# A change to a kernel

A Trainium2 kernel in Tile for eight cores. Each change is traced through the code before it is run; then its result is given, and at the end why.

## The reference

~~~python
import numpy as np
import jax
import jax.numpy as jnp
def _softmax(x, axis=-1):
    return jax.nn.softmax(x, axis=axis)
def _gelu(x):
    return jax.nn.gelu(x, approximate=True)
def _silu(x):
    return jax.nn.silu(x)
def _sigmoid(x):
    return jax.nn.sigmoid(x)
def _layernorm(x, axis=-1, eps=1e-05):
    m = jnp.mean(x, axis=axis, keepdims=True)
    v = jnp.var(x, axis=axis, keepdims=True)
    return (x - m) / jnp.sqrt(v + eps)
def _scatter_add(tgt, idx, src, axis=0):
    return tgt.at[idx].add(src)
def _segment_sum(src, seg, n):
    return jax.ops.segment_sum(src, seg, n)
kernel_name = 'mk_seq_preln_d1_jaxref_r4_a3904e'
def setup_float32(seed: int=0):
    np.random.seed(seed)
    _w = jnp.asarray
    def _L0_attn_setup():
        import jax, jax.numpy as jnp
        from jax import lax
        import numpy as np
        B, S, D = (4, 512, 256)
        D_INNER, D_STATE, D_CONV = (512, 16, 4)
        def silu(v):
            return v * jax.nn.sigmoid(v)
        key = jax.random.key(0)
        ks = jax.random.split(key, 7)
        return {'x': jax.random.normal(ks[0], (B, S, D), jnp.float32), 'w_in': jax.random.normal(ks[1], (D, 2 * D_INNER), jnp.float32) * 0.02, 'conv_w': jax.random.normal(ks[2], (D_INNER, 1, D_CONV), jnp.float32) * 0.1, 'conv_b': jax.random.normal(ks[3], (D_INNER,), jnp.float32) * 0.01, 'w_B': jax.random.normal(ks[4], (D_INNER, D_STATE), jnp.float32) * 0.02, 'w_C': jax.random.normal(ks[5], (D_STATE, D_INNER), jnp.float32) * 0.02, 'w_out': jax.random.normal(ks[6], (D_INNER, D), jnp.float32) * 0.02}
    _L0_attn_in = _L0_attn_setup()
    def _L0_ffn_setup():
        import jax, jax.numpy as jnp
        import numpy as np
        TOP_K = 2
        key = jax.random.key(0)
        ks = jax.random.split(key, 6)
        B, S, D, E = (8, 1024, 256, 8)
        s = 1.0 / np.sqrt(D)
        return {'x': jax.random.normal(ks[0], (B, S, D), dtype=jnp.float32), 'Wr': jax.random.normal(ks[1], (D, E), dtype=jnp.float32) * s, 'br': jnp.zeros((E,), dtype=jnp.float32), 'W1': jax.random.normal(ks[2], (E, D, D), dtype=jnp.float32) * s, 'b1': jnp.zeros((E, D), dtype=jnp.float32), 'W2': jax.random.normal(ks[3], (E, D, D), dtype=jnp.float32) * s, 'b2': jnp.zeros((E, D), dtype=jnp.float32)}
    _L0_ffn_in = _L0_ffn_setup()
    _d = {'L0_attn_x': _L0_attn_in['x'], 'L0_attn_w_in': _L0_attn_in['w_in'], 'L0_attn_conv_w': _L0_attn_in['conv_w'], 'L0_attn_conv_b': _L0_attn_in['conv_b'], 'L0_attn_w_B': _L0_attn_in['w_B'], 'L0_attn_w_C': _L0_attn_in['w_C'], 'L0_attn_w_out': _L0_attn_in['w_out'], 'L0_ffn_Wr': _L0_ffn_in['Wr'], 'L0_ffn_br': _L0_ffn_in['br'], 'L0_ffn_W1': _L0_ffn_in['W1'], 'L0_ffn_b1': _L0_ffn_in['b1'], 'L0_ffn_W2': _L0_ffn_in['W2'], 'L0_ffn_b2': _L0_ffn_in['b2']}
    _x0 = _d['L0_attn_x']
    _d['L0_attn_x'] = jax.random.normal(jax.random.fold_in(jax.random.key(0), 1), (8, 1024, 256), dtype=_x0.dtype)
    del _x0
    return _d
def reference_float32(L0_attn_x, L0_attn_w_in, L0_attn_conv_w, L0_attn_conv_b, L0_attn_w_B, L0_attn_w_C, L0_attn_w_out, L0_ffn_Wr, L0_ffn_br, L0_ffn_W1, L0_ffn_b1, L0_ffn_W2, L0_ffn_b2):
    def _L0_attn_ref(x, w_in, conv_w, conv_b, w_B, w_C, w_out):
        import jax, jax.numpy as jnp
        from jax import lax
        import numpy as np
        B, S, D = (4, 512, 256)
        D_INNER, D_STATE, D_CONV = (512, 16, 4)
        def silu(v):
            return v * jax.nn.sigmoid(v)
        d_inner = conv_w.shape[0]
        d_conv = conv_w.shape[2]
        xz = x @ w_in
        xp, z = jnp.split(xz, 2, axis=-1)
        xc = lax.conv_general_dilated(xp.transpose(0, 2, 1), conv_w, window_strides=(1,), padding=[(d_conv - 1, 0)], dimension_numbers=('NCH', 'OIH', 'NCH'), feature_group_count=d_inner)
        xc = (xc + conv_b[None, :, None]).transpose(0, 2, 1)
        xc = silu(xc)
        h0 = jnp.zeros((xc.shape[0], w_B.shape[1]), xc.dtype)
        def step(h, xt):
            h = h * 0.9 + 0.1 * (xt @ w_B)
            return (h, h @ w_C)
        _, ys = lax.scan(step, h0, xc.transpose(1, 0, 2))
        y = ys.transpose(1, 0, 2) * silu(z)
        return y @ w_out
    def _L0_ffn_ref(x, Wr, br, W1, b1, W2, b2):
        import jax, jax.numpy as jnp
        import numpy as np
        TOP_K = 2
        k = TOP_K
        scores0 = x[:, 0, :] @ Wr + br
        _, idx = jax.lax.top_k(scores0, k)
        W1g, b1g = (W1[idx], b1[idx])
        W2g, b2g = (W2[idx], b2[idx])
        h = jnp.einsum('bsd,bkde->bkse', x, W1g) + b1g[:, :, None, :]
        h = jax.nn.gelu(h, approximate=False)
        o = jnp.einsum('bkse,bkef->bksf', h, W2g) + b2g[:, :, None, :]
        return jnp.sum(o, axis=1) / k
    x = L0_attn_x
    x = x + _L0_attn_ref(_layernorm(x, axis=-1), L0_attn_w_in, L0_attn_conv_w, L0_attn_conv_b, L0_attn_w_B, L0_attn_w_C, L0_attn_w_out)
    x = x + _L0_ffn_ref(_layernorm(x, axis=-1), L0_ffn_Wr, L0_ffn_br, L0_ffn_W1, L0_ffn_b1, L0_ffn_W2, L0_ffn_b2)
    return x
_drawn_inputs = setup_float32
def setup_float32(seed=0):
    import zlib
    import numpy as np
    out = dict(_drawn_inputs(seed))
    spreads = {'L0_ffn_br': (0.0, 0.1), 'L0_ffn_b1': (0.0, 0.8), 'L0_ffn_b2': (0.0, 2.0)}
    factors = {'L0_attn_w_in': 8.0,
     'L0_attn_conv_w': 8.0,
     'L0_attn_conv_b': 8.0,
     'L0_attn_w_B': 8.0,
     'L0_attn_w_C': 8.0,
     'L0_attn_w_out': 8.0,
     'L0_ffn_Wr': 3.65,
     'L0_ffn_W1': 3.131,
     'L0_ffn_W2': 2.772}
    for name, (base, spread) in spreads.items():
        noise = np.random.default_rng([zlib.crc32(name.encode()), seed]).standard_normal(out[name].shape)
        drawn = base * np.exp(spread * noise) if base else spread * noise
        out[name] = jnp.asarray(drawn.astype(out[name].dtype))
    for name, factor in factors.items():
        out[name] = (out[name] * factor).astype(out[name].dtype)
    return out
def setup_inputs():
    return {k: jnp.asarray(v).astype(jnp.bfloat16) for k, v in setup_float32(0).items()}
def reference(**inputs):
    out = reference_float32(**{k: v.astype(jnp.float32) for k, v in inputs.items()})
    return jax.tree.map(lambda v: v.astype(jnp.bfloat16), out)
~~~

## The kernel

This version passes the check below.

~~~python
import numpy as np
import concourse.bass as bass
from concourse import mybir
from concourse.libnrt import (
    PhysicalAddress,
    get_dma_mask_from_physical,
    logical_to_physical_core_id,
)
F32 = mybir.dt.float32
BF = mybir.dt.bfloat16
U32 = mybir.dt.uint32
ALU = mybir.AluOpType
ACT = mybir.ActivationFunctionType
ENG = mybir.EngineType
S, D, DI, NS, NE = 1024, 256, 512, 16, 8
EPS = 1e-5
def input_shard_spec():
    return {"L0_attn_x": (("core_a", "core_b", "hbm"), None, None)}
def kernel(tc, ins, outs):
    nc = tc.nc
    x, w_in = ins["L0_attn_x"], ins["L0_attn_w_in"]
    conv_w, conv_b = ins["L0_attn_conv_w"], ins["L0_attn_conv_b"]
    w_B, w_C, w_out = ins["L0_attn_w_B"], ins["L0_attn_w_C"], ins["L0_attn_w_out"]
    Wr, br = ins["L0_ffn_Wr"], ins["L0_ffn_br"]
    W1, b1, W2, b2 = (ins["L0_ffn_" + n] for n in ("W1", "b1", "W2", "b2"))
    out = outs[0]
    ident_d = nc.inline_tensor(
        np.concatenate([np.eye(128), np.tile(np.eye(32), (4, 1))], axis=1).astype(np.float32),
        name="ident_tbl",
    )
    with (
        tc.tile_pool(name="const", bufs=1) as cp,
        tc.tile_pool(name="work", bufs=1) as wp,
        tc.tile_pool(name="small", bufs=2) as sp,
        tc.tile_pool(name="ps", bufs=8, space=bass.MemoryType.PSUM) as pp,
    ):
        def psum(dt=F32, n=512):
            return pp.tile([128, n], dt, name="ps", tag="ps")
        xs = [cp.tile([128, 2, D], BF, name=f"x{g}") for g in range(4)]
        xv = x[0].rearrange("(g p j) d -> g p j d", g=4, p=128)
        wi = cp.tile([128, 2, 2 * DI], BF, name="wi")
        wiv = w_in.rearrange("(k p) n -> p k n", p=128)
        nc.sync.dma_start(out=xs[0][:], in_=xv[0])
        nc.scalar.dma_start(out=xs[1][:], in_=xv[1])
        nc.sync.dma_start(out=wi[:, :, 0:DI], in_=wiv[:, :, 0:DI])
        nc.scalar.dma_start(out=wi[:, :, DI:], in_=wiv[:, :, DI:])
        nc.sync.dma_start(out=xs[2][:], in_=xv[2])
        nc.sync.dma_start(out=xs[3][:], in_=xv[3])
        ident_f = cp.tile([128, 160], F32, name="ident_f")
        nc.gpsimd.dma_start(out=ident_f[:], in_=ident_d[:])
        cw = cp.tile([128, 4, 4], BF, name="cw")
        nc.gpsimd.dma_start(out=cw[:], in_=conv_w.rearrange("(m p) o k -> p m (o k)", p=128))
        cb = cp.tile([128, 4], BF, name="cb")
        wB = cp.tile([128, 4, 32], BF, name="wB")
        nc.vector.memset(wB[:], 0.0)
        for m in range(4):
            ps_ = slice(32 * m, 32 * m + 32)
            nc.gpsimd.dma_start(
                out=cb[ps_, :],
                in_=conv_b[128 * m : 128 * m + 128].rearrange("(g i) -> i g", g=4),
                allow_slow_non_contiguous=True,
            )
            nc.gpsimd.dma_start(
                out=wB[ps_, :, 0:NS],
                in_=w_B[128 * m : 128 * m + 128, :].rearrange("(g i) s -> i g s", g=4),
            )
        wC = cp.tile([128, DI], BF, name="wC")
        nc.vector.memset(wC[:], 0.0)
        for q in range(4):
            nc.sync.dma_start(out=wC[32 * q : 32 * q + NS, :], in_=w_C[:, :])
        wo = cp.tile([128, 4, D], BF, name="wo")
        nc.sync.dma_start(out=wo[:], in_=w_out.rearrange("(m p) d -> p m d", p=128))
        wr = cp.tile([128, 2, NE], BF, name="wr")
        nc.sync.dma_start(out=wr[:], in_=Wr.rearrange("(k p) e -> p k e", p=128))
        brs = cp.tile([1, NE], BF, name="brs")
        nc.sync.dma_start(out=brs[:], in_=br[None, :])
        ident = cp.tile([128, 128], BF, name="ident")
        nc.vector.tensor_copy(ident[:], ident_f[:, 0:128])
        m32 = cp.tile([128, 32], BF, name="m32")
        nc.vector.tensor_copy(m32[:], ident_f[:, 128:160])
        cwf = cp.tile([128, 4, 4], F32, name="cwf")
        nc.vector.tensor_copy(cwf[:], cw[:])
        cbf = cp.tile([128, 4], F32, name="cbf")
        nc.vector.tensor_copy(cbf[:], cb[:])
        dg = cp.tile([128, 16, 32], BF, name="dg")
        for i in range(16):
            nc.vector.tensor_scalar(
                out=dg[:, i, :], in0=m32[:], scalar1=cwf[:, i // 4, i % 4 : i % 4 + 1],
                scalar2=None, op0=ALU.mult,
            )
        nhalf = cp.tile([128, 2], F32, name="nhalf")
        nc.vector.memset(nhalf[:], -0.5)
        decay = cp.tile([128, 512], F32, name="decay")
        nc.vector.memset(decay[:], 0.9)
        xnT = wp.tile([128, 2, S], BF, name="xnT")
        x1nT = wp.tile([128, 2, S], BF, name="x1nT")
        xpT = wp.tile([128, 4, S + 3], BF, name="xpT")
        nc.vector.memset(xpT[:, :, 0:3], 0.0)
        h = [wp.tile([128, 512], BF, name=f"h{i}") for i in range(2)]
        x1 = [wp.tile([128, 2, D], BF, name=f"x1_{g}") for g in range(4)]
        x1b = [wp.tile([128, 2, D], BF, name=f"x1b_{g}") for g in range(4)]
        w1s = wp.tile([128, 2, 2, D], BF, name="w1s")
        w2s = wp.tile([128, 2, 2, D], BF, name="w2s")
        b1s = wp.tile([128, 2, 2], BF, name="b1s")
        b2s = wp.tile([128, 2, D], BF, name="b2s")
        b2h = wp.tile([128, D], F32, name="b2h")
        mine = [wp.tile([128, 2, D], BF, name=f"mine{g}") for g in range(4)]
        recv = [wp.tile([128, 8, 2 * D], BF, name=f"recv{g}") for g in range(4)]
        def layernorm_T(src, dst, g):
            st = sp.tile([128, 2, 6], F32, name="st")
            mv = sp.tile([128, 2, 2], F32, name="mv")
            for j in range(2):
                nc.vector.bn_stats(out=st[:, j, :], in_=src[:, j, :])
            for j in range(2):
                nc.vector.bn_aggr(out=mv[:, j, :], in_=st[:, j, :])
            ve = sp.tile([128, 2], F32, name="ve")
            nc.vector.tensor_scalar(out=ve[:], in0=mv[:, :, 1], scalar1=EPS, scalar2=None, op0=ALU.add)
            rs = sp.tile([128, 2], F32, name="rs")
            nc.gpsimd.tensor_tensor(out=rs[:], in0=ve[:], in1=nhalf[:], op=ALU.pow)
            xn = sp.tile([128, 2, D], BF, name="xn")
            for j in range(2):
                nc.vector.tensor_scalar(
                    out=xn[:, j, :], in0=src[:, j, :], scalar1=mv[:, j, 0:1],
                    scalar2=rs[:, j : j + 1], op0=ALU.subtract, op1=ALU.mult,
                )
            pt = psum(BF, 1024)
            ptv = pt[:, 0:512].rearrange("p (k j c) -> p k j c", k=2, j=2)
            for j in range(2):
                for k in range(2):
                    nc.tensor.transpose(ptv[:, k, j, :], xn[:, j, 128 * k : 128 * k + 128], ident[:])
            for k in range(2):
                nc.vector.tensor_copy(
                    dst[:, k, 256 * g : 256 * g + 256].rearrange("p (c j) -> p c j", j=2),
                    ptv[:, k].rearrange("p j c -> p c j"),
                )
        def stage1(hf):
            for g in (2 * hf, 2 * hf + 1):
                layernorm_T(xs[g], xnT, g)
            t0 = 512 * hf
            sz = sp.tile([128, 4, 512], BF, name="sz")
            for m in range(4):
                ps = psum()
                for k in range(2):
                    nc.tensor.matmul(ps[:], wi[:, k, 128 * m : 128 * m + 128],
                                     xnT[:, k, t0 : t0 + 512], start=k == 0, stop=k == 1)
                nc.vector.tensor_copy(xpT[:, m, 3 + t0 : 3 + t0 + 512], ps[:])
            for m in range(4):
                ps = psum()
                for k in range(2):
                    nc.tensor.matmul(ps[:], wi[:, k, DI + 128 * m : DI + 128 * m + 128],
                                     xnT[:, k, t0 : t0 + 512], start=k == 0, stop=k == 1)
                nc.scalar.activation(sz[:, m, :], ps[:], ACT.Silu)
            cps = [psum() for _ in range(4)]
            for kk in range(4):
                for g in range(4):
                    for m in range(4):
                        r = slice(32 * g, 32 * g + 32)
                        nc.tensor.matmul(
                            cps[g][32 * m : 32 * m + 32, :], dg[r, 4 * m + kk, :],
                            xpT[r, m, t0 + kk : t0 + kk + 512], start=kk == 0, stop=kk == 3,
                        )
            xc = sp.tile([128, 4, 512], BF, name="xc")
            for g in range(4):
                nc.scalar.activation(xc[:, g, :], cps[g][:], ACT.Silu, bias=cbf[:, g : g + 1])
            ups = psum()
            for g in range(4):
                nc.tensor.matmul(ups[32 * g : 32 * g + 32, :], wB[:, g, :], xc[:, g, :], start=True, stop=True)
            nc.vector.tensor_tensor_scan(
                out=h[hf][:], data0=decay[:], data1=ups[:],
                initial=0.0 if hf == 0 else h[0][:, 511:512], op0=ALU.mult, op1=ALU.add,
            )
            yT = sp.tile([128, 4, 512], BF, name="yT")
            for m in range(4):
                ps = psum()
                nc.tensor.matmul(ps[:], wC[:, 128 * m : 128 * m + 128], h[hf][:], start=True, stop=True)
                nc.vector.scalar_tensor_tensor(
                    out=yT[:, m, :], in0=ps[:], scalar=0.1, in1=sz[:, m, :], op0=ALU.mult, op1=ALU.mult
                )
            for g in (2 * hf, 2 * hf + 1):
                ps = psum()
                for j in range(2):
                    for m in range(4):
                        yv = yT[:, m, 256 * (g % 2) : 256 * (g % 2) + 256].rearrange("p (c j) -> p j c", j=2)
                        nc.tensor.matmul(ps[:, 256 * j : 256 * j + 256], yv[:, j, :], wo[:, m, :],
                                         start=m == 0, stop=m == 3)
                nc.vector.tensor_tensor(
                    out=x1[g][:].rearrange("p j d -> p (j d)"), in0=ps[:],
                    in1=xs[g][:].rearrange("p j d -> p (j d)"), op=ALU.add,
                )
                layernorm_T(x1[g], x1nT, g)
        def route():
            ps = psum()
            for k in range(2):
                nc.tensor.matmul(ps[0:1, 0:NE], x1nT[:, k, 0:1], wr[:, k, :], start=k == 0, stop=k == 1)
            sc = sp.tile([1, NE], F32, name="sc")
            nc.vector.tensor_tensor(out=sc[:], in0=ps[0:1, 0:NE], in1=brs[:], op=ALU.add)
            mx = sp.tile([1, 8], F32, name="mx")
            ix = sp.tile([1, 8], U32, name="ix")
            nc.vector.max_with_indices(mx[:], ix[:], sc[:])
            for e in range(2):
                r = nc.sync.value_load(ix[0:1, e : e + 1], min_val=0, max_val=NE - 1)
                nc.sync.dma_start(out=w1s[:, e], in_=W1[bass.ds(r, 1)].rearrange("o (k p) n -> p (o k) n", p=128))
                nc.sync.dma_start(out=b1s[:, e], in_=b1[bass.ds(r, 1)].rearrange("o (m p) -> p (o m)", p=128),
                                  allow_slow_non_contiguous=True)
            for e in range(2):
                r = nc.gpsimd.value_load(ix[0:1, e : e + 1], min_val=0, max_val=NE - 1)
                nc.gpsimd.dma_start(out=w2s[:, e], in_=W2[bass.ds(r, 1)].rearrange("o (k p) n -> p (o k) n", p=128))
                nc.gpsimd.dma_start(out=b2s[:, e], in_=b2[bass.ds(r, 1)].to_broadcast([128, D]))
            nc.vector.tensor_tensor(out=b2h[:], in0=b2s[:, 0], in1=b2s[:, 1], op=ALU.add)
            nc.vector.tensor_scalar(out=b2h[:], in0=b2h[:], scalar1=0.5, scalar2=None, op0=ALU.mult)
        def stage2(hf, tcc):
            t0 = 512 * hf
            hT = sp.tile([128, 2, 2, 512], BF, name="hT")
            b1f = sp.tile([128, 2, 2], F32, name="b1f")
            nc.vector.tensor_copy(b1f[:], b1s[:])
            for e in range(2):
                for m in range(2):
                    ps = psum()
                    for k in range(2):
                        nc.tensor.matmul(ps[:], w1s[:, e, k, 128 * m : 128 * m + 128],
                                         x1nT[:, k, t0 : t0 + 512], start=k == 0, stop=k == 1)
                    nc.scalar.activation(hT[:, e, m, :], ps[:], ACT.Gelu, bias=b1f[:, e, m : m + 1])
            for g in (2 * hf, 2 * hf + 1):
                for j in range(2):
                    nc.gpsimd.tensor_tensor(out=x1b[g][:, j, :], in0=x1[g][:, j, :], in1=b2h[:], op=ALU.add)
                ps = psum()
                for j in range(2):
                    for e in range(2):
                        for k in range(2):
                            hv = hT[:, e, k, 256 * (g % 2) : 256 * (g % 2) + 256].rearrange("p (c j) -> p j c", j=2)
                            nc.tensor.matmul(ps[:, 256 * j : 256 * j + 256], hv[:, j, :], w2s[:, e, k, :],
                                             start=(e, k) == (0, 0), stop=(e, k) == (1, 1))
                nc.vector.scalar_tensor_tensor(
                    out=mine[g][:].rearrange("p j d -> p (j d)"), in0=ps[:], scalar=0.5,
                    in1=x1b[g][:].rearrange("p j d -> p (j d)"), op0=ALU.mult, op1=ALU.add,
                )
                send(g, tcc)
        ov = out.rearrange("b (g p j) d -> g p b (j d)", g=4, p=128)
        def send(g, tcc):
            mv_ = mine[g][:].rearrange("p j d -> p (j d)")
            for arm in tc.SwitchCoreId([ENG.Pool, ENG.SP], n=128):
                rank = arm.logical % 8
                root = logical_to_physical_core_id(arm.logical - rank, arm.node_id_4)
                pa = PhysicalAddress.from_phys(root, node_id=arm.pa.node_id)
                if rank:
                    tcc.remote_dma(
                        recv[g][:, rank, :], mv_, remote_sem=tcc.sems[g],
                        pid=pa.pnc, routing_id=pa.rid,
                        dma_engine_mask=get_dma_mask_from_physical(arm.pa.phys, root),
                    )
                else:
                    tcc.wait_entry_barrier(synchronizes=[])
                    total = 0
                    for r in range(1, 8):
                        src = logical_to_physical_core_id(arm.logical + r, arm.node_id_4)
                        total += get_dma_mask_from_physical(src, root).bit_count()
                    tcc.wait_inc(tcc.sems[g], total, acquire=[recv[g][:]])
                    nc.sync.dma_start(out=ov[g][:, 0, :], in_=mv_)
                    nc.sync.dma_start(out=ov[g][:, 1:8, :], in_=recv[g][:, 1:8, :])
        stage1(0)
        route()
        stage1(1)
        with tc.collective(replica_groups=[list(range(8))], shared_outs=[r[:] for r in recv], sems=4) as tcc:
            stage2(0, tcc)
            stage2(1, tcc)
~~~

## The check

Each version is built for the chip and then run in the instruction-level simulator with its race detector on. The run must end, and the outputs must be finite and agree with the reference within bounds. A version can fail by a data race, a semaphore race, a deadlock, NaN or inf, wrong values, a read of memory that it has not written, or a refusal by the build. The simulator fills memory that was never written with NaN and refuses most reads of bytes that still belong to an earlier tile. Tile gives a tile its slot at its first write; tiles of one tag take their slots in the order in which the code first writes them, while other ready work may be reordered; a deadlock over slots is found when the kernel is built.

## Change 1, to the kernel above

~~~diff
--- before.py
+++ after.py
@@ -1,4 +1,3 @@
-import numpy as np
 import concourse.bass as bass
 from concourse import mybir
 from concourse.libnrt import (
@@ -6,14 +5,19 @@
     get_dma_mask_from_physical,
     logical_to_physical_core_id,
 )
+from concourse.masks import make_identity
 F32 = mybir.dt.float32
+I32 = mybir.dt.int32
 BF = mybir.dt.bfloat16
 U32 = mybir.dt.uint32
 ALU = mybir.AluOpType
 ACT = mybir.ActivationFunctionType
+AX = mybir.AxisListType
 ENG = mybir.EngineType
 S, D, DI, NS, NE = 1024, 256, 512, 16, 8
 EPS = 1e-5
+RSQRT_SEED = 0x5F3759DF
+CHUNKS = [(0, 1), (2, 3)]
 def input_shard_spec():
     return {"L0_attn_x": (("core_a", "core_b", "hbm"), None, None)}
 def kernel(tc, ins, outs):
@@ -24,174 +28,234 @@
     Wr, br = ins["L0_ffn_Wr"], ins["L0_ffn_br"]
     W1, b1, W2, b2 = (ins["L0_ffn_" + n] for n in ("W1", "b1", "W2", "b2"))
     out = outs[0]
-    ident_d = nc.inline_tensor(
-        np.concatenate([np.eye(128), np.tile(np.eye(32), (4, 1))], axis=1).astype(np.float32),
-        name="ident_tbl",
-    )
+    chunk_of = {g: c for c, gs in enumerate(CHUNKS) for g in gs}
+    NC = len(CHUNKS)
+    width = [256 * len(gs) for gs in CHUNKS]
     with (
         tc.tile_pool(name="const", bufs=1) as cp,
-        tc.tile_pool(name="work", bufs=1) as wp,
-        tc.tile_pool(name="small", bufs=2) as sp,
+        tc.tile_pool(name="small", bufs=4) as sp,
         tc.tile_pool(name="ps", bufs=8, space=bass.MemoryType.PSUM) as pp,
     ):
         def psum(dt=F32, n=512):
             return pp.tile([128, n], dt, name="ps", tag="ps")
-        xs = [cp.tile([128, 2, D], BF, name=f"x{g}") for g in range(4)]
+        def ctile(shape, dt, name):
+            return cp.tile(shape, dt, name=name)
+        recv = [ctile([128, 8, 2 * D], BF, f"recv{g}") for g in range(4)]
+        xs = [ctile([128, 2, D], BF, f"x{g}") for g in range(4)]
+        wi = [ctile([128, 2, DI], BF, f"wi{i}") for i in range(2)]
+        cw = ctile([128, 4, 4], BF, "cw")
+        cb16 = ctile([16, 32], BF, "cb16")
+        wB = ctile([128, 4, 32], BF, "wB")
+        wC = ctile([128, DI], BF, "wC")
+        wo = ctile([128, 4, D], BF, "wo")
+        wr = ctile([128, 2, NE], BF, "wr")
+        brs = ctile([1, NE], BF, "brs")
+        ident = ctile([128, 128], BF, "ident")
+        m32 = ctile([128, 32], BF, "m32")
+        cbf = ctile([128, 4], F32, "cbf")
+        dg = ctile([128, 16, 32], BF, "dg")
+        nhalf = ctile([128, 2], F32, "nhalf")
+        decay = ctile([128, 512], F32, "decay")
+        warm = ctile([128, 512], BF, "warm")
+        ones = ctile([128, 128], BF, "ones")
+        xnT = [ctile([128, 2, w], BF, f"xnT{c}") for c, w in enumerate(width)]
+        x1nT = [ctile([128, 2, w], BF, f"x1nT{c}") for c, w in enumerate(width)]
+        xpT = [[ctile([128, w + 3], BF, f"xpT{c}_{m}") for m in range(4)] for c, w in enumerate(width)]
+        sz = [[ctile([128, w], BF, f"sz{c}_{m}") for m in range(4)] for c, w in enumerate(width)]
+        xc = [[ctile([128, w], BF, f"xc{c}_{m}") for m in range(4)] for c, w in enumerate(width)]
+        yT = [[ctile([128, 256], BF, f"yT{g}_{m}") for m in range(4)] for g in range(4)]
+        hT = [[ctile([128, w], BF, f"hT{c}_{i}") for i in range(4)] for c, w in enumerate(width)]
+        h = [ctile([128, w], BF, f"h{c}") for c, w in enumerate(width)]
+        x1 = [ctile([128, 2, D], BF, f"x1_{g}") for g in range(4)]
+        mine = [ctile([128, 2, D], BF, f"mine{g}") for g in range(4)]
+        w1s = [ctile([128, 2, D], BF, f"w1s{e}") for e in range(2)]
+        w2s = [ctile([128, 2, D], BF, f"w2s{e}") for e in range(2)]
+        b12 = ctile([128, 2 * D], BF, "b12")
+        b1f = ctile([128, 2, 2], F32, "b1f")
+        st = [ctile([128, 2, 6], F32, f"st{i}") for i in range(8)]
+        mv = [ctile([128, 2, 2], F32, f"mv{i}") for i in range(8)]
+        rs = [ctile([128, 2], F32, f"rs{i}") for i in range(8)]
+        xn = [ctile([128, 2, D], BF, f"xn{i}") for i in range(8)]
+        cps, sbank, ups = {}, {}, {}
         xv = x[0].rearrange("(g p j) d -> g p j d", g=4, p=128)
-        wi = cp.tile([128, 2, 2 * DI], BF, name="wi")
         wiv = w_in.rearrange("(k p) n -> p k n", p=128)
-        nc.sync.dma_start(out=xs[0][:], in_=xv[0])
-        nc.scalar.dma_start(out=xs[1][:], in_=xv[1])
-        nc.sync.dma_start(out=wi[:, :, 0:DI], in_=wiv[:, :, 0:DI])
-        nc.scalar.dma_start(out=wi[:, :, DI:], in_=wiv[:, :, DI:])
-        nc.sync.dma_start(out=xs[2][:], in_=xv[2])
-        nc.sync.dma_start(out=xs[3][:], in_=xv[3])
-        ident_f = cp.tile([128, 160], F32, name="ident_f")
-        nc.gpsimd.dma_start(out=ident_f[:], in_=ident_d[:])
-        cw = cp.tile([128, 4, 4], BF, name="cw")
-        nc.gpsimd.dma_start(out=cw[:], in_=conv_w.rearrange("(m p) o k -> p m (o k)", p=128))
-        cb = cp.tile([128, 4], BF, name="cb")
-        wB = cp.tile([128, 4, 32], BF, name="wB")
-        nc.vector.memset(wB[:], 0.0)
-        for m in range(4):
-            ps_ = slice(32 * m, 32 * m + 32)
-            nc.gpsimd.dma_start(
-                out=cb[ps_, :],
-                in_=conv_b[128 * m : 128 * m + 128].rearrange("(g i) -> i g", g=4),
-                allow_slow_non_contiguous=True,
+        def loads():
+            nc.sync.dma_start(out=xs[0][:], in_=xv[0])
+            nc.scalar.dma_start(out=xs[1][:], in_=xv[1])
+            nc.sync.dma_start(out=wi[0][:], in_=wiv[:, :, 0:DI])
+            nc.scalar.dma_start(out=wi[1][:], in_=wiv[:, :, DI:])
+            nc.sync.dma_start(out=cw[:], in_=conv_w.rearrange("(m p) o k -> p m (o k)", p=128))
+            nc.sync.dma_start(out=xs[2][:], in_=xv[2])
+            nc.sync.dma_start(out=xs[3][:], in_=xv[3])
+            nc.sync.dma_start(out=cb16[:], in_=conv_b.rearrange("(r i) -> r i", i=32))
+            for m in range(4):
+                nc.sync.dma_start(
+                    out=wB[32 * m : 32 * m + 32, :, 0:NS],
+                    in_=w_B[128 * m : 128 * m + 128, :].rearrange("(g i) s -> i g s", g=4),
+                )
+            for q in range(4):
+                nc.sync.dma_start(out=wC[32 * q : 32 * q + NS, :], in_=w_C[:, :])
+            nc.sync.dma_start(out=wo[:], in_=w_out.rearrange("(m p) d -> p m d", p=128))
+            nc.sync.dma_start(out=wr[:], in_=Wr.rearrange("(k p) e -> p k e", p=128))
+            nc.sync.dma_start(out=brs[:], in_=br[None, :])
+        def setup():
+            nc.vector.memset(warm[:], 0.0)
+            nc.vector.memset(wB[:], 0.0)
+            nc.vector.memset(nhalf[:], -0.5)
+            nc.vector.memset(wC[:], 0.0)
+            nc.vector.memset(decay[:], 0.9)
+            nc.vector.memset(ones[:], 1.0)
+            nc.vector.memset(b12[:], 0.0)
+            make_identity(nc, ident[:])
+            for m in range(4):
+                nc.vector.memset(xpT[0][m][:, 0:3], 0.0)
+            with nc.allow_low_precision("0/1 mask"):
+                nc.vector.tensor_reduce(
+                    out=m32[:], in_=ident[:].rearrange("p (q c) -> p c q", q=4), axis=AX.X, op=ALU.add
+                )
+        def warmup(n):
+            ps = psum()
+            for _ in range(n):
+                nc.tensor.matmul(ps[:], warm[:, 0:128], warm[:], start=True, stop=True)
+        def diag():
+            nc.gpsimd.tensor_tensor(
+                out=dg[:], in0=m32[:].unsqueeze(1).to_broadcast([128, 16, 32]),
+                in1=cw[:].rearrange("p m k -> p (m k)").unsqueeze(2).to_broadcast([128, 16, 32]),
+                op=ALU.mult,
             )
-            nc.gpsimd.dma_start(
-                out=wB[ps_, :, 0:NS],
-                in_=w_B[128 * m : 128 * m + 128, :].rearrange("(g i) s -> i g s", g=4),
-            )
-        wC = cp.tile([128, DI], BF, name="wC")
-        nc.vector.memset(wC[:], 0.0)
-        for q in range(4):
-            nc.sync.dma_start(out=wC[32 * q : 32 * q + NS, :], in_=w_C[:, :])
-        wo = cp.tile([128, 4, D], BF, name="wo")
-        nc.sync.dma_start(out=wo[:], in_=w_out.rearrange("(m p) d -> p m d", p=128))
-        wr = cp.tile([128, 2, NE], BF, name="wr")
-        nc.sync.dma_start(out=wr[:], in_=Wr.rearrange("(k p) e -> p k e", p=128))
-        brs = cp.tile([1, NE], BF, name="brs")
-        nc.sync.dma_start(out=brs[:], in_=br[None, :])
-        ident = cp.tile([128, 128], BF, name="ident")
-        nc.vector.tensor_copy(ident[:], ident_f[:, 0:128])
-        m32 = cp.tile([128, 32], BF, name="m32")
-        nc.vector.tensor_copy(m32[:], ident_f[:, 128:160])
-        cwf = cp.tile([128, 4, 4], F32, name="cwf")
-        nc.vector.tensor_copy(cwf[:], cw[:])
-        cbf = cp.tile([128, 4], F32, name="cbf")
-        nc.vector.tensor_copy(cbf[:], cb[:])
-        dg = cp.tile([128, 16, 32], BF, name="dg")
-        for i in range(16):
-            nc.vector.tensor_scalar(
-                out=dg[:, i, :], in0=m32[:], scalar1=cwf[:, i // 4, i % 4 : i % 4 + 1],
-                scalar2=None, op0=ALU.mult,
-            )
-        nhalf = cp.tile([128, 2], F32, name="nhalf")
-        nc.vector.memset(nhalf[:], -0.5)
-        decay = cp.tile([128, 512], F32, name="decay")
-        nc.vector.memset(decay[:], 0.9)
-        xnT = wp.tile([128, 2, S], BF, name="xnT")
-        x1nT = wp.tile([128, 2, S], BF, name="x1nT")
-        xpT = wp.tile([128, 4, S + 3], BF, name="xpT")
-        nc.vector.memset(xpT[:, :, 0:3], 0.0)
-        h = [wp.tile([128, 512], BF, name=f"h{i}") for i in range(2)]
-        x1 = [wp.tile([128, 2, D], BF, name=f"x1_{g}") for g in range(4)]
-        x1b = [wp.tile([128, 2, D], BF, name=f"x1b_{g}") for g in range(4)]
-        w1s = wp.tile([128, 2, 2, D], BF, name="w1s")
-        w2s = wp.tile([128, 2, 2, D], BF, name="w2s")
-        b1s = wp.tile([128, 2, 2], BF, name="b1s")
-        b2s = wp.tile([128, 2, D], BF, name="b2s")
-        b2h = wp.tile([128, D], F32, name="b2h")
-        mine = [wp.tile([128, 2, D], BF, name=f"mine{g}") for g in range(4)]
-        recv = [wp.tile([128, 8, 2 * D], BF, name=f"recv{g}") for g in range(4)]
-        def layernorm_T(src, dst, g):
-            st = sp.tile([128, 2, 6], F32, name="st")
-            mv = sp.tile([128, 2, 2], F32, name="mv")
-            for j in range(2):
-                nc.vector.bn_stats(out=st[:, j, :], in_=src[:, j, :])
-            for j in range(2):
-                nc.vector.bn_aggr(out=mv[:, j, :], in_=st[:, j, :])
+        def conv_bias():
+            ps = psum()
+            for m in range(4):
+                nc.tensor.matmul(ps[32 * m : 32 * m + 32, 0:4], cb16[:, :], ident[0:16, 4 * m : 4 * m + 4],
+                                 start=True, stop=True)
+            nc.vector.tensor_copy(cbf[:], ps[:, 0:4])
+        def ln_stats(src, i):
+            for j in range(2):
+                nc.vector.bn_stats(out=st[i][:, j, :], in_=src[:, j, :])
+            for j in range(2):
+                nc.vector.bn_aggr(out=mv[i][:, j, :], in_=st[i][:, j, :])
+        def rstd_pool(i):
             ve = sp.tile([128, 2], F32, name="ve")
-            nc.vector.tensor_scalar(out=ve[:], in0=mv[:, :, 1], scalar1=EPS, scalar2=None, op0=ALU.add)
-            rs = sp.tile([128, 2], F32, name="rs")
-            nc.gpsimd.tensor_tensor(out=rs[:], in0=ve[:], in1=nhalf[:], op=ALU.pow)
-            xn = sp.tile([128, 2, D], BF, name="xn")
+            nc.vector.tensor_scalar(out=ve[:], in0=mv[i][:, :, 1], scalar1=EPS, scalar2=None, op0=ALU.add)
+            nc.gpsimd.tensor_tensor(out=rs[i][:], in0=ve[:], in1=nhalf[:], op=ALU.pow)
+        def rstd_newton(i):
+            ve = sp.tile([128, 2], F32, name="ve")
+            t = sp.tile([128, 2], F32, name="nt")
+            y = rs[i]
+            nc.vector.tensor_scalar(out=ve[:], in0=mv[i][:, :, 1], scalar1=EPS, scalar2=None, op0=ALU.add)
+            nc.vector.tensor_scalar(out=t[:].bitcast(I32), in0=ve[:].bitcast(I32), scalar1=1, scalar2=None,
+                                    op0=ALU.logical_shift_right)
+            nc.vector.tensor_scalar(out=y[:].bitcast(I32), in0=t[:].bitcast(I32), scalar1=-1,
+                                    scalar2=RSQRT_SEED, op0=ALU.mult, op1=ALU.add)
+            for _ in range(3):
+                nc.vector.scalar_tensor_tensor(out=t[:], in0=y[:], scalar=-0.5, in1=y[:], op0=ALU.mult, op1=ALU.mult)
+                nc.vector.tensor_tensor(out=t[:], in0=t[:], in1=ve[:], op=ALU.mult)
+                nc.vector.scalar_tensor_tensor(out=y[:], in0=t[:], scalar=1.5, in1=y[:], op0=ALU.add, op1=ALU.mult)
+        def ln_apply(src, i):
             for j in range(2):
                 nc.vector.tensor_scalar(
-                    out=xn[:, j, :], in0=src[:, j, :], scalar1=mv[:, j, 0:1],
-                    scalar2=rs[:, j : j + 1], op0=ALU.subtract, op1=ALU.mult,
-                )
-            pt = psum(BF, 1024)
-            ptv = pt[:, 0:512].rearrange("p (k j c) -> p k j c", k=2, j=2)
-            for j in range(2):
-                for k in range(2):
-                    nc.tensor.transpose(ptv[:, k, j, :], xn[:, j, 128 * k : 128 * k + 128], ident[:])
+                    out=xn[i][:, j, :], in0=src[:, j, :], scalar1=mv[i][:, j, 0:1],
+                    scalar2=rs[i][:, j : j + 1], op0=ALU.subtract, op1=ALU.mult,
+                )
+        def ln_apply_pool(src, i):
+            nmr = sp.tile([128, 2], F32, name="nmr")
+            nc.vector.scalar_tensor_tensor(out=nmr[:], in0=mv[i][:, :, 0], scalar=-1.0, in1=rs[i][:],
+                                           op0=ALU.mult, op1=ALU.mult)
+            for j in range(2):
+                nc.gpsimd.tensor_scalar(
+                    out=xn[i][:, j, :], in0=src[:, j, :], scalar1=rs[i][:, j : j + 1],
+                    scalar2=nmr[:, j : j + 1], op0=ALU.mult, op1=ALU.add,
+                )
+        def transposes(dst, g, i, engines):
+            off = 256 * CHUNKS[chunk_of[g]].index(g)
             for k in range(2):
-                nc.vector.tensor_copy(
-                    dst[:, k, 256 * g : 256 * g + 256].rearrange("p (c j) -> p c j", j=2),
-                    ptv[:, k].rearrange("p j c -> p c j"),
-                )
-        def stage1(hf):
-            for g in (2 * hf, 2 * hf + 1):
-                layernorm_T(xs[g], xnT, g)
-            t0 = 512 * hf
-            sz = sp.tile([128, 4, 512], BF, name="sz")
+                pt = psum(BF, 1024)
+                for j in range(2):
+                    nc.tensor.transpose(pt[:, 128 * j : 128 * j + 128], xn[i][:, j, 128 * k : 128 * k + 128], ident[:])
+                d_ = dst[chunk_of[g]][:, k, off : off + 256].rearrange("p (c j) -> p c j", j=2)
+                s_ = pt[:, 0:256].rearrange("p (j c) -> p c j", j=2)
+                if engines[k] == "v":
+                    nc.vector.tensor_copy(d_, s_)
+                else:
+                    nc.scalar.copy(d_, s_)
+        def xp(c, engines):
+            w = width[c]
             for m in range(4):
                 ps = psum()
                 for k in range(2):
-                    nc.tensor.matmul(ps[:], wi[:, k, 128 * m : 128 * m + 128],
-                                     xnT[:, k, t0 : t0 + 512], start=k == 0, stop=k == 1)
-                nc.vector.tensor_copy(xpT[:, m, 3 + t0 : 3 + t0 + 512], ps[:])
+                    nc.tensor.matmul(ps[:, 0:w], wi[0][:, k, 128 * m : 128 * m + 128], xnT[c][:, k, :],
+                                     start=k == 0, stop=k == 1)
+                if c:
+                    nc.gpsimd.tensor_copy(xpT[c][m][:, 0:3], xpT[c - 1][m][:, width[c - 1] : width[c - 1] + 3])
+                if engines[m] == "v":
+                    nc.vector.tensor_copy(xpT[c][m][:, 3 : 3 + w], ps[:, 0:w])
+                else:
+                    nc.scalar.copy(xpT[c][m][:, 3 : 3 + w], ps[:, 0:w])
+        def zz(c):
+            w = width[c]
             for m in range(4):
                 ps = psum()
                 for k in range(2):
-                    nc.tensor.matmul(ps[:], wi[:, k, DI + 128 * m : DI + 128 * m + 128],
-                                     xnT[:, k, t0 : t0 + 512], start=k == 0, stop=k == 1)
-                nc.scalar.activation(sz[:, m, :], ps[:], ACT.Silu)
-            cps = [psum() for _ in range(4)]
+                    nc.tensor.matmul(ps[:, 0:w], wi[1][:, k, 128 * m : 128 * m + 128], xnT[c][:, k, :],
+                                     start=k == 0, stop=k == 1)
+                nc.scalar.activation(sz[c][m][:], ps[:, 0:w], ACT.Silu)
+        def conv(c):
+            w = width[c]
+            cps[c] = [psum() for _ in range(4)]
             for kk in range(4):
                 for g in range(4):
                     for m in range(4):
                         r = slice(32 * g, 32 * g + 32)
                         nc.tensor.matmul(
-                            cps[g][32 * m : 32 * m + 32, :], dg[r, 4 * m + kk, :],
-                            xpT[r, m, t0 + kk : t0 + kk + 512], start=kk == 0, stop=kk == 3,
+                            cps[c][g][32 * m : 32 * m + 32, 0:w], dg[r, 4 * m + kk, :],
+                            xpT[c][m][r, kk : kk + w], start=kk == 0, stop=kk == 3,
                         )
-            xc = sp.tile([128, 4, 512], BF, name="xc")
+        def xc_silu(c):
+            w = width[c]
             for g in range(4):
-                nc.scalar.activation(xc[:, g, :], cps[g][:], ACT.Silu, bias=cbf[:, g : g + 1])
-            ups = psum()
+                nc.scalar.activation(xc[c][g][:], cps[c][g][:, 0:w], ACT.Silu, bias=cbf[:, g : g + 1])
+        def bmm(c):
+            w = width[c]
+            ups[c] = psum()
             for g in range(4):
-                nc.tensor.matmul(ups[32 * g : 32 * g + 32, :], wB[:, g, :], xc[:, g, :], start=True, stop=True)
+                nc.tensor.matmul(ups[c][32 * g : 32 * g + 32, 0:w], wB[:, g, :], xc[c][g][:], start=True, stop=True)
+        def scan(c):
+            w = width[c]
             nc.vector.tensor_tensor_scan(
-                out=h[hf][:], data0=decay[:], data1=ups[:],
-                initial=0.0 if hf == 0 else h[0][:, 511:512], op0=ALU.mult, op1=ALU.add,
+                out=h[c][:], data0=decay[:, 0:w], data1=ups[c][:, 0:w],
+                initial=h[c - 1][:, width[c - 1] - 1 : width[c - 1]] if c else 0.0, op0=ALU.mult, op1=ALU.add,
             )
-            yT = sp.tile([128, 4, 512], BF, name="yT")
-            for m in range(4):
-                ps = psum()
-                nc.tensor.matmul(ps[:], wC[:, 128 * m : 128 * m + 128], h[hf][:], start=True, stop=True)
+        def cmm(c):
+            w = width[c]
+            sbank[c] = [psum() for _ in range(4)]
+            for m in range(4):
+                nc.tensor.matmul(sbank[c][m][:, 0:w], wC[:, 128 * m : 128 * m + 128], h[c][:], start=True, stop=True)
+        def gate(c, g):
+            off = 256 * CHUNKS[c].index(g)
+            for m in range(4):
                 nc.vector.scalar_tensor_tensor(
-                    out=yT[:, m, :], in0=ps[:], scalar=0.1, in1=sz[:, m, :], op0=ALU.mult, op1=ALU.mult
-                )
-            for g in (2 * hf, 2 * hf + 1):
-                ps = psum()
-                for j in range(2):
-                    for m in range(4):
-                        yv = yT[:, m, 256 * (g % 2) : 256 * (g % 2) + 256].rearrange("p (c j) -> p j c", j=2)
-                        nc.tensor.matmul(ps[:, 256 * j : 256 * j + 256], yv[:, j, :], wo[:, m, :],
-                                         start=m == 0, stop=m == 3)
-                nc.vector.tensor_tensor(
-                    out=x1[g][:].rearrange("p j d -> p (j d)"), in0=ps[:],
-                    in1=xs[g][:].rearrange("p j d -> p (j d)"), op=ALU.add,
-                )
-                layernorm_T(x1[g], x1nT, g)
+                    out=yT[g][m][:], in0=sbank[c][m][:, off : off + 256], scalar=0.1,
+                    in1=sz[c][m][:, off : off + 256], op0=ALU.mult, op1=ALU.mult,
+                )
+        def outp(g):
+            ps = psum()
+            for j in range(2):
+                for m in range(4):
+                    yv = yT[g][m][:].rearrange("p (c j) -> p j c", j=2)
+                    nc.tensor.matmul(ps[:, 256 * j : 256 * j + 256], yv[:, j, :], wo[:, m, :],
+                                     start=m == 0, stop=m == 3)
+            nc.vector.tensor_tensor(
+                out=x1[g][:].rearrange("p j d -> p (j d)"), in0=ps[:],
+                in1=xs[g][:].rearrange("p j d -> p (j d)"), op=ALU.add,
+            )
+        def ln2(g):
+            ln_stats(x1[g], 4 + g)
+            rstd_newton(4 + g)
+            ln_apply(x1[g], 4 + g)
         def route():
             ps = psum()
             for k in range(2):
-                nc.tensor.matmul(ps[0:1, 0:NE], x1nT[:, k, 0:1], wr[:, k, :], start=k == 0, stop=k == 1)
+                nc.tensor.matmul(ps[0:1, 0:NE], x1nT[0][:, k, 0:1], wr[:, k, :], start=k == 0, stop=k == 1)
             sc = sp.tile([1, NE], F32, name="sc")
             nc.vector.tensor_tensor(out=sc[:], in0=ps[0:1, 0:NE], in1=brs[:], op=ALU.add)
             mx = sp.tile([1, 8], F32, name="mx")
@@ -199,67 +263,122 @@
             nc.vector.max_with_indices(mx[:], ix[:], sc[:])
             for e in range(2):
                 r = nc.sync.value_load(ix[0:1, e : e + 1], min_val=0, max_val=NE - 1)
-                nc.sync.dma_start(out=w1s[:, e], in_=W1[bass.ds(r, 1)].rearrange("o (k p) n -> p (o k) n", p=128))
-                nc.sync.dma_start(out=b1s[:, e], in_=b1[bass.ds(r, 1)].rearrange("o (m p) -> p (o m)", p=128),
-                                  allow_slow_non_contiguous=True)
+                nc.sync.dma_start(out=w1s[e][:], in_=W1[bass.ds(r, 1)].rearrange("o (k p) n -> p (o k) n", p=128))
+                nc.sync.dma_start(out=b12[e : e + 1, 0:D], in_=b1[bass.ds(r, 1)])
             for e in range(2):
                 r = nc.gpsimd.value_load(ix[0:1, e : e + 1], min_val=0, max_val=NE - 1)
-                nc.gpsimd.dma_start(out=w2s[:, e], in_=W2[bass.ds(r, 1)].rearrange("o (k p) n -> p (o k) n", p=128))
-                nc.gpsimd.dma_start(out=b2s[:, e], in_=b2[bass.ds(r, 1)].to_broadcast([128, D]))
-            nc.vector.tensor_tensor(out=b2h[:], in0=b2s[:, 0], in1=b2s[:, 1], op=ALU.add)
-            nc.vector.tensor_scalar(out=b2h[:], in0=b2h[:], scalar1=0.5, scalar2=None, op0=ALU.mult)
-        def stage2(hf, tcc):
-            t0 = 512 * hf
-            hT = sp.tile([128, 2, 2, 512], BF, name="hT")
-            b1f = sp.tile([128, 2, 2], F32, name="b1f")
-            nc.vector.tensor_copy(b1f[:], b1s[:])
+                nc.gpsimd.dma_start(out=w2s[e][:], in_=W2[bass.ds(r, 1)].rearrange("o (k p) n -> p (o k) n", p=128))
+                nc.gpsimd.dma_start(out=b12[e : e + 1, D:], in_=b2[bass.ds(r, 1)])
+        def b1_bias():
+            ps = psum()
+            for m in range(2):
+                nc.tensor.matmul(ps[:, 2 * m : 2 * m + 2], b12[:, 128 * m : 128 * m + 128], ident[:, 0:2],
+                                 start=True, stop=True)
+            nc.vector.tensor_copy(b1f[:].rearrange("p m e -> p (m e)"), ps[:, 0:4])
+        def ffn1(c):
+            w = width[c]
             for e in range(2):
                 for m in range(2):
                     ps = psum()
                     for k in range(2):
-                        nc.tensor.matmul(ps[:], w1s[:, e, k, 128 * m : 128 * m + 128],
-                                         x1nT[:, k, t0 : t0 + 512], start=k == 0, stop=k == 1)
-                    nc.scalar.activation(hT[:, e, m, :], ps[:], ACT.Gelu, bias=b1f[:, e, m : m + 1])
-            for g in (2 * hf, 2 * hf + 1):
-                for j in range(2):
-                    nc.gpsimd.tensor_tensor(out=x1b[g][:, j, :], in0=x1[g][:, j, :], in1=b2h[:], op=ALU.add)
-                ps = psum()
-                for j in range(2):
-                    for e in range(2):
-                        for k in range(2):
-                            hv = hT[:, e, k, 256 * (g % 2) : 256 * (g % 2) + 256].rearrange("p (c j) -> p j c", j=2)
-                            nc.tensor.matmul(ps[:, 256 * j : 256 * j + 256], hv[:, j, :], w2s[:, e, k, :],
-                                             start=(e, k) == (0, 0), stop=(e, k) == (1, 1))
-                nc.vector.scalar_tensor_tensor(
-                    out=mine[g][:].rearrange("p j d -> p (j d)"), in0=ps[:], scalar=0.5,
-                    in1=x1b[g][:].rearrange("p j d -> p (j d)"), op0=ALU.mult, op1=ALU.add,
-                )
-                send(g, tcc)
+                        nc.tensor.matmul(ps[:, 0:w], w1s[e][:, k, 128 * m : 128 * m + 128], x1nT[c][:, k, :],
+                                         start=k == 0, stop=k == 1)
+                    nc.scalar.activation(hT[c][2 * e + m][:], ps[:, 0:w], ACT.Gelu, bias=b1f[:, m, e : e + 1])
+        def ffn2(g):
+            c = chunk_of[g]
+            off = 256 * CHUNKS[c].index(g)
+            ps = psum()
+            for j in range(2):
+                nc.tensor.matmul(ps[:, 256 * j : 256 * j + 256], ones[:], b12[:, D:], start=True, stop=False)
+                for e in range(2):
+                    for k in range(2):
+                        hv = hT[c][2 * e + k][:, off : off + 256].rearrange("p (c j) -> p j c", j=2)
+                        nc.tensor.matmul(ps[:, 256 * j : 256 * j + 256], hv[:, j, :], w2s[e][:, k, :],
+                                         start=False, stop=(e, k) == (1, 1))
+            nc.vector.scalar_tensor_tensor(
+                out=mine[g][:].rearrange("p j d -> p (j d)"), in0=ps[:], scalar=0.5,
+                in1=x1[g][:].rearrange("p j d -> p (j d)"), op0=ALU.mult, op1=ALU.add,
+            )
         ov = out.rearrange("b (g p j) d -> g p b (j d)", g=4, p=128)
-        def send(g, tcc):
-            mv_ = mine[g][:].rearrange("p j d -> p (j d)")
+        def send(gs, tcc):
             for arm in tc.SwitchCoreId([ENG.Pool, ENG.SP], n=128):
                 rank = arm.logical % 8
                 root = logical_to_physical_core_id(arm.logical - rank, arm.node_id_4)
                 pa = PhysicalAddress.from_phys(root, node_id=arm.pa.node_id)
-                if rank:
-                    tcc.remote_dma(
-                        recv[g][:, rank, :], mv_, remote_sem=tcc.sems[g],
-                        pid=pa.pnc, routing_id=pa.rid,
-                        dma_engine_mask=get_dma_mask_from_physical(arm.pa.phys, root),
-                    )
-                else:
+                if not rank:
                     tcc.wait_entry_barrier(synchronizes=[])
-                    total = 0
-                    for r in range(1, 8):
-                        src = logical_to_physical_core_id(arm.logical + r, arm.node_id_4)
-                        total += get_dma_mask_from_physical(src, root).bit_count()
-                    tcc.wait_inc(tcc.sems[g], total, acquire=[recv[g][:]])
-                    nc.sync.dma_start(out=ov[g][:, 0, :], in_=mv_)
-                    nc.sync.dma_start(out=ov[g][:, 1:8, :], in_=recv[g][:, 1:8, :])
-        stage1(0)
-        route()
-        stage1(1)
+                for g in gs:
+                    mv_ = mine[g][:].rearrange("p j d -> p (j d)")
+                    if rank:
+                        tcc.remote_dma(
+                            recv[g][:, rank, :], mv_, remote_sem=tcc.sems[g],
+                            pid=pa.pnc, routing_id=pa.rid,
+                            dma_engine_mask=get_dma_mask_from_physical(arm.pa.phys, root),
+                        )
+                    else:
+                        total = 0
+                        for r in range(1, 8):
+                            src = logical_to_physical_core_id(arm.logical + r, arm.node_id_4)
+                            total += get_dma_mask_from_physical(src, root).bit_count()
+                        tcc.wait_inc(tcc.sems[g], total, acquire=[recv[g][:]])
+                        nc.sync.dma_start(out=ov[g][:, 0, :], in_=mv_)
+                        nc.sync.dma_start(out=ov[g][:, 1:8, :], in_=recv[g][:, 1:8, :])
         with tc.collective(replica_groups=[list(range(8))], shared_outs=[r[:] for r in recv], sems=4) as tcc:
-            stage2(0, tcc)
-            stage2(1, tcc)
+            with tc.manual_schedule(engines={ENG.PE, ENG.DVE, ENG.Activation, ENG.Pool, ENG.SP}):
+                loads()
+                setup()
+                warmup(10)
+                for g in (0, 1):
+                    ln_stats(xs[g], g)
+                    rstd_pool(g)
+                for g in (0, 1):
+                    ln_apply(xs[g], g)
+                    transposes(xnT, g, g, "va")
+                diag()
+                conv_bias()
+                xp(0, "avav")
+                for g in (2, 3):
+                    ln_stats(xs[g], g)
+                    rstd_pool(g)
+                zz(0)
+                for g in (2, 3):
+                    ln_apply_pool(xs[g], g)
+                conv(0)
+                for g in (2, 3):
+                    transposes(xnT, g, g, "vv")
+                xc_silu(0)
+                xp(1, "vvvv")
+                bmm(0)
+                scan(0)
+                zz(1)
+                cmm(0)
+                gate(0, 0)
+                gate(0, 1)
+                conv(1)
+                outp(0)
+                ln2(0)
+                outp(1)
+                transposes(x1nT, 0, 4, "vv")
+                route()
+                xc_silu(1)
+                bmm(1)
+                scan(1)
+                ln2(1)
+                transposes(x1nT, 1, 5, "vv")
+                cmm(1)
+                gate(1, 2)
+                gate(1, 3)
+                b1_bias()
+                ffn1(0)
+                outp(2)
+                ln2(2)
+                ffn2(0)
+                outp(3)
+                ffn2(1)
+                transposes(x1nT, 2, 6, "va")
+                ln2(3)
+                transposes(x1nT, 3, 7, "va")
+                ffn1(1)
+                ffn2(2)
+                ffn2(3)
+                send((0, 1, 2, 3), tcc)
~~~

### Trace

1. The diff in order.
 - Imports: numpy goes; `make_identity`, `I32`, `AX`, `RSQRT_SEED = 0x5F3759DF` and `CHUNKS = [(0, 1), (2, 3)]` come, so `width = [512, 512]`.
 - Pools: "work" goes, "small" has 4 buffers; nearly every tile is now a named const tile. Tag "ps" keeps 8 slots of one bank.
 - `loads()`: all input DMAs, those into `wB` and `wC` among them. `setup()`: memsets of `warm`, `wB`, `nhalf`, `wC`, `decay`, `ones`, `b12`, `xpT[0]`; identity and `m32`.
 - `diag`, `conv_bias`, `b1_bias`: diagonal weights on GpSimd, biases by matmul against the identity.
 - `rstd_newton`, `ln_apply_pool`: new normalisation paths.
 - `transposes`, `xp`, `zz`, `conv`, `cmm`, `gate`, `outp`: the same work cut into pieces, with a 3-column copy between conv chunks.
 - `route`, `ffn1`, `ffn2`: the b2 term is added by a matmul with `ones`.
 - `send` takes all four g; everything runs under `manual_schedule` inside the collective.

2. PSUM slots. Warmup takes 1 bank, the transposes of g 0 and 1 take 4, `conv_bias` 1, `xp(0)` 4, `zz(0)` 4, `conv(0)` 4. Do the four `conv` banks starve the PE? After `conv(0)` come 4 transpose tiles (total 8), then `xp(1)` needs a ninth. That waits at worst on `xc_silu(0)`, which ACT reaches after its `zz(0)` work and which needs only `conv(0)` and `cbf`, both earlier. After `conv(1)`: `outp(0)`, `outp(1)` and two transposes make 8; `route` then waits at worst on `xc_silu(1)`, which follows only `zz(1)` on ACT. `cmm(0)` holds 4 banks until `gate(0, 0)` and `gate(0, 1)`, which stand on DVE before the add of `outp(0)`. No cycle appears.

3. `conv_bias`. `cb16[r, i] = conv_b[32r+i]`. The matmul with `ident[0:16, 4m:4m+4]` gives out[i, j] = cb16[4m+j, i] = conv_b[128m+32j+i] at partition 32m+i. For m=0, j=0 that is conv_b[i]; for m=3, j=3 it is conv_b[480+i]. The removed DMA put the same elements there. Each m writes its own 32-partition quadrant, and the Trainium skill's PSUM page states that a start clears bits only in the quadrants written, so the four groups do not disturb one another.

4. `m32` and `diag`. The reduce over q of `ident[p, 32q+c]` gives 1 where p % 32 == c. `dg[p, 4m+k, c] = m32[p, c] * cw[p, m, k]`, the former product. All operands are SBUF, legal for GpSimd.

5. Conv history. `xpT[0][m]` is 515 wide and its columns 512..514 hold t = 509..511. `xp(1)` copies them to columns 0..2 of `xpT[1][m]`; `xpT[0]` columns 0..2 are zeroed in `setup`. Every column that `conv(1)` reads, kk=0 (0..511) to kk=3 (3..514), has a writer.

6. `rstd_newton`. The shift gives bits >> 1; times -1 plus the seed in fp32 loses some low bits, which only coarsens the seed. t = -0.5·y²·ve, then (t + 1.5)·y, three times: the correct Newton step. `ln_apply_pool` forms x·rs - mean·rs, equal to the former expression.

7. `b12`. Its memset stands in `setup`; the row DMAs stand in `route`, far later. Rows 0 and 1 end up holding the biases and rows 2..127 zero. `ones` against `b12[:, D:]` sums both b2 rows; the factor 0.5 then halves that sum as before. `b1_bias` gives ps[i, 2m+e] = b1 of expert e at 128m+i, read as `b1f[:, m, e : e + 1]`. In `ffn2` group j=0 is complete before j=1 starts in the same bank, and clearing bits leaves the data.

8. `wB` and `wC`: who writes last before the first read? The removed code had `nc.vector.memset(wB[:], 0.0)` in front of its DMAs, and `nc.vector.memset(wC[:], 0.0)` in front of the `for q in range(4)` DMAs. The new body calls `loads()` and then `setup()`. In `loads()`: `out=wB[32 * m : 32 * m + 32, :, 0:NS]` for m=0..3, and `out=wC[32 * q : 32 * q + NS, :]` for q=0..3. In `setup()`, traced afterwards: `nc.vector.memset(wB[:], 0.0)` and `nc.vector.memset(wC[:], 0.0)` over the whole tiles.

9. Could the memset still execute first, being on another engine with no data to wait for? Write-after-write dependencies follow the order in which the instructions are traced: a full memset overlapping an earlier DMA's bytes waits for that DMA. Manual scheduling fixes engine order; no line exempts these two from the dependency. So the DMA lands first and DVE zeros it. No race is left, since the pair is ordered, only the wrong way round. No later line writes `wB` or `wC` again.

10. Following the zeros. For g=0..3 `bmm(0)` multiplies `wB[:, g, :]` = 0 with `xc`, so `ups` is 0 everywhere. The scan gives h = 0.9·0 + 0 = 0 from column 0 to 511; chunk 1 begins with `h[0][:, 511:512]` = 0 and stays 0. `cmm` with a zero `wC` is 0 as well, so `yT` is 0, `outp` adds 0 and `x1 = xs`. The whole attention branch vanishes, for all rows and cores. Is the branch large enough to count? With all attention weight factors at 8, xz has a spread near 0.16·16 = 2.6, and `w_out` has 0.16 over 512 terms; the branch is of the order of x or larger. The second layernorm, the expert choice and the output all change. Everything stays finite: the variance of x is about 1.

11. The remaining `setup` memsets have no earlier DMA: `warm`, `nhalf`, `decay`, `ones`, `xpT[0]`. `cw`, `cb16`, `wo`, `wr`, `brs` are written only in `loads()`. `memset(wB[:])` holds DVE until its DMAs arrive on the SP queue; those wait on nothing computed, so there is no hang.

12. `send`. Rank 0 waits on the entry barrier once, then on `tcc.sems[g]` with its own total for each g, one semaphore per g. Ranks 1 to 7 write `recv[g][:, rank, :]`, disjoint slices, each tile used for nothing else. Pool and SP have no work behind it that another engine needs.

13. Weighing. Slots, banks, shapes and semaphores close. One fault is certain on every schedule: the zero fills of `wB` and `wC` follow their loads in program order, so the state-space branch is zero and the output is finite but wrong. The internals of `make_identity` and of manual scheduling are not printed and leave a small remainder. The forecast is wrong values.

Verdict before the run: it gives wrong values (chance of passing: 4 in 100).

### Result

The version gave wrong values.

~~~text
AssertionError: relative error 1.008040e+00 > 2e-2
assert 1.0080400808191592 < 0.02
~~~

## Trying a fix

Steps 8 to 10 found it: `setup()` zeroes `wB` and `wC` after `loads()`, so the attention branch is lost and the relative error is 1.008040 against the bound 2e-2. Both fills must precede their DMAs; swapping the two calls restores that order and keeps both bodies.

~~~diff
--- before.py
+++ after.py
@@ -326,6 +326,6 @@
         with tc.collective(replica_groups=[list(range(8))], shared_outs=[r[:] for r in recv], sems=4) as tcc:
             with tc.manual_schedule(engines={ENG.PE, ENG.DVE, ENG.Activation, ENG.Pool, ENG.SP}):
+                setup()
                 loads()
-                setup()
                 warmup(10)
                 for g in (0, 1):
~~~

The DMAs into `wB` and `wC` now come later in program order than the fills and wait for them, leaving real weights and zero padding. Nothing in `setup()` reads a loaded tile, and DVE no longer waits for SP there, so no cycle or slot is added. The remaining risk is a numeric slip in `rstd_newton`, the bias matmuls or `ffn2` that the wiped branch hid; recounting those indices shows none, so a pass is likely. Chance of passing: 90 in 100.

The patched version passed the check.

The run confirms the order fault and the swap; the patched version was not run on a chip. The patch cures the fault and keeps every helper of the change. The DMAs into `wB` and `wC`, with those issued behind them on SP, now wait for the fills on DVE. The pass also clears `rstd_newton`, the bias matmuls and `ffn2` within the bound. No other printed place needs mending.

## Why change 1 failed

The deciding rule is Tile's dependency order: of two writes to the same bytes, two matmuls or PE transposes aside, the one later in program order waits for the earlier one and stays. Before the change each fill stood in front of its own DMAs, so the zeros remained only in the padding that the DMAs leave alone. A chip would compute the same wrong result, since the erasure is ordered by semaphores; not run there.

The trace in hindsight. The forecast was right, by the real cause. Steps 8 to 10 decided it, and they hold. Step 2 holds: its total of 8 counts the 4 banks of `conv(0)` and the 4 transpose tiles after them. Step 1 is false in "`loads()`: all input DMAs": the DMAs from `W1`, `b1`, `W2` and `b2` stand in `route`, as step 7 says of the bias rows; the forecast did not rest on it. Step 9 leaned on manual scheduling keeping the dependency, which no printed line shows; the finite error and the pass after the swap settle that doubt. Step 12 is false where it has rank 0 wait on `tcc.sems[g]`: `tcc.wait_inc` as written here only declares the count and holds no engine, and it is the DMA out of `recv[g]`, named in `acquire=`, that waits for it. The forecast did not rest on that, and the pass shows no fault in `send` in the simulator.

To carry over. When a change gathers loads and zero fills into separate helpers, check for each tile that gets both that the full-tile fill still comes before the partial DMA in program order.
